# A change to a kernel

A Trainium2 kernel in raw Bass. Each change is traced through the code before it is run; then its result is given, and at the end why.

## The inputs

The reference program's inputs, by name, type and shape:

~~~text
x: float32 [64, 64, 128]
ctx_1024: float32 [64, 64, 128]
mask_SxS2_bk0: bool [64, 64]
L0_xattn_Wq: float32 [128, 128]
L0_xattn_Wk: float32 [128, 128]
L0_xattn_Wv: float32 [128, 128]
L0_xattn_Wo: float32 [128, 128]
L0_ffn_ln_g: float32 [128]
L0_ffn_ln_b: float32 [128]
L0_ffn_Wr: float32 [128, 7]
L0_ffn_W1: float32 [7, 128, 512]
L0_ffn_W3: float32 [7, 128, 512]
L0_ffn_W2: float32 [7, 512, 128]
L0_ffn_W1s: float32 [128, 512]
L0_ffn_W3s: float32 [128, 512]
L0_ffn_W2s: float32 [512, 128]
~~~

## The kernel

This version passes the check below. Parts that the changes do not touch are left out, as marked.

~~~python
from contextlib import ExitStack
import concourse.bass as bass
from concourse import mybir
F32 = mybir.dt.float32
F16 = mybir.dt.float16
BF16 = mybir.dt.bfloat16
I32 = mybir.dt.int32
U32 = mybir.dt.uint32
U8 = mybir.dt.uint8
ALU = mybir.AluOpType
ACT = mybir.ActivationFunctionType
X = mybir.AxisListType.X
P = 128
EPS = 1e-5
CAPACITY_TOKENS = 4 * 256
TOP_K = 2
BANKS = 8
BANK = 512
def at_least(engine, semaphore, value):
    if isinstance(value, int) and value <= 0:
        return
    engine.wait_ge(semaphore, value)
class Chain:
    def __init__(self, engine, semaphore):
        self.engine, self.semaphore, self.count = engine, semaphore, 0
    def then(self, instruction):
        self.count += 1
        instruction.then_inc(self.semaphore, 1)
        self.engine.wait_ge(self.semaphore, self.count)
def xattn_moe(nc, x, ctx, mask, wq, wk, wv, wo, ln_g, ln_b, wr, w1, w3, w2, w1s, w3s, w2s, normed, out):
    B, S, D = x.shape
    T = B * S
    NT = T // P
    H = 16
    HD = D // H
    SCALE = float(HD) ** -0.5
    E, _, F = w1.shape
    FB = F // P
    CAP = -(-5 * CAPACITY_TOKENS * TOP_K // (4 * E))
    EB = -(-CAP // P)
    NB = E * EB
    G = P // 32
    J = H // G
    HH = H // 2
    CH = 4
    NC = NT // CH
    assert S * 2 == P and D == P and HH * S == BANK and NT % (2 * CH) == 0
    x_tiles = x.rearrange("b s d -> (b s) d").rearrange("(t p) d -> p t d", p=P)
# ... lines 49 to 51 left out
    with ExitStack() as stack:
        def sb(name, shape, dtype=F32):
            return stack.enter_context(nc.sbuf_tensor(name, shape, dtype))
        def sem(name):
            return stack.enter_context(nc.semaphore(name))
        bank = [stack.enter_context(nc.psum_tensor(f"bank{i}", [P, BANK], F32)) for i in range(BANKS)]
# ... lines 58 to 60 left out
        w1_sb = sb("w1_sb", [P, E + 1, F])
        w3_sb = sb("w3_sb", [P, E + 1, F])
        w2_sb = sb("w2_sb", [P, E + 1, FB, D])
        g_col = sb("g_col", [P, 1])
        b_col = sb("b_col", [P, 1])
        ident = sb("ident", [P, P])
        q_select = sb("q_select", [P, S], BF16)
        mask_u8 = sb("mask_u8", [P, S], U8)
# ... lines 69 to 71 left out
        slot_mask = sb("slot_mask", [P, J, P], F16)
        j_index = sb("j_index", [P, J, P], I32)
        p_index = sb("p_index", [P, 1], I32)
        p_head = sb("p_head", [P, 1], I32)
        p_head_f = sb("p_head_f", [P, 1])
        x_sb = sb("x_sb", [P, NT, D])
        ctx_sb = sb("ctx_sb", [P, 2, D])
        x1_now = sb("x1_now", [P, 2, D])
        stats_now = sb("stats_now", [P, 2, 6])
        stats_all = sb("stats_all", [P, NT, 6])
        moments = sb("moments", [P, NT, 2])
        rstd = sb("rstd", [P, NT])
        shift = sb("shift", [P, NT])
        newton = sb("newton", [P, NT])
        variance = sb("variance", [P, NT])
        xn = sb("xn", [P, 2, D])
        xc_t = sb("xc_t", [P, 2, 2, P])
        qk_parts = sb("qk_parts", [P, 2, 2, P], F16)
        q_masked = sb("q_masked", [P, 2, 2, G, P], F16)
# ... lines 91 to 103 left out
        CT = TOP_K * NT
# ... lines 105 to 128 left out
        LC = 8
        VALS = 5
# ... lines 131 to 141 left out
        slot_gate = sb("slot_gate", [P, NB])
        from_row = sb("from_row", [P, NB], I32)
        to_row = sb("to_row", [P, NB], I32)
        p_index_f = sb("p_index_f", [P, 1])
        tile_index = sb("tile_index", [P, NT], I32)
        iota_i = sb("iota_i", [P, P], I32)
        zero_rows = sb("zero_rows", [P, D])
        xe = sb("xe", [P, NB, D])
# ... lines 150 to 152 left out
        ye = sb("ye", [P, 2, EB, D])
        x_loaded = [sem("x_loaded0"), sem("x_loaded1")]
        w_loaded = sem("w_loaded")
        small_loaded = sem("small_loaded")
        shared_loaded = sem("shared_loaded")
        experts_loaded = sem("experts_loaded")
        ctx_loaded = [sem("ctx_loaded0"), sem("ctx_loaded1")]
        pool_consts = sem("pool_consts")
        pool_step = sem("pool_step")
        dve_step = sem("dve_step")
        mask_ready = sem("mask_ready")
        w_transposed = sem("w_transposed")
        w_ready = sem("w_ready")
# ... lines 166 to 169 left out
        qk_high = sem("qk_high")
# ... lines 171 to 173 left out
        x_scaled = sem("x_scaled")
        t_scaled = sem("t_scaled")
# ... lines 176 to 217 left out
        COUNT_SLOT = 10
        TABLE_SLOT = 18
        def down_bank(n, k):
            return bank[k][:, 0:P] if n == NC + E - 1 else bank[4 + n % 2][:, k * P:(k + 1) * P]
        block = stack.enter_context(nc.Block())
        FIRST, LAST = -3, NT + 3
        LOOP_FROM, LOOP_TO = 4, NT - 4
        SPLIT = 24
        def pipeline(engine, step, before=None):
            for i in range(FIRST, LOOP_FROM):
                if before and i in before:
                    before[i]()
                step(i, i % 2)
            with engine.Fori(LOOP_FROM // 2, LOOP_TO // 2, 1) as pair:
                step(pair * 2, 0)
                step(pair * 2 + 1, 1)
            for i in range(LOOP_TO, LAST):
                if before and i in before:
                    before[i]()
                step(i, i % 2)
        def live(n):
            return not isinstance(n, int) or 0 <= n < NT
        @block.sync
        def _(sp):
            q = NT // 4
            for n, w in enumerate((wq, wk, wv, wo)):
                sp.dma_start(w_raw[:, n, :], w).then_inc(w_loaded, 16)
            sp.dma_start(x_sb[:, 0:q, :], x_tiles[:, 0:q, :]).then_inc(x_loaded[0], 16)
            for n in range(2):
                sp.dma_start(ctx_sb[:, n, :], ctx_rows[n * P:(n + 1) * P, :]).then_inc(ctx_loaded[n], 16)
                sp.dma_start(mask_u8[n * S:(n + 1) * S, :], mask).then_inc(small_loaded, 16)
            for n in range(1, 4):
                sp.dma_start(x_sb[:, n * q:(n + 1) * q, :], x_tiles[:, n * q:(n + 1) * q, :]).then_inc(x_loaded[1], 16)
            sp.dma_start(g_col[:, :], ln_g.rearrange("(p a) -> p a", a=1)).then_inc(small_loaded, 16)
            sp.dma_start(b_col[:, :], ln_b.rearrange("(p a) -> p a", a=1)).then_inc(small_loaded, 16)
            sp.dma_start(wr_sb[:, :], wr).then_inc(small_loaded, 16)
            sp.dma_start(w1_sb[:, E, :], w1s).then_inc(shared_loaded, 16)
            sp.dma_start(w3_sb[:, E, :], w3s).then_inc(shared_loaded, 16)
            sp.dma_start(w2_sb[:, E, :, :], w2s.rearrange("(f p) d -> p f d", p=P)).then_inc(shared_loaded, 16)
            with sp.Fori(1, NT // 2, 1) as pair:
                for par in range(2):
                    n = pair * 2 + par
                    sp.wait_ge(xc_transposed, n - 1)
                    sp.dma_start(ctx_sb[:, par, :], ctx_rows[bass.ds(n * P, P), :]).then_inc(ctx_loaded[par], 16)
            with sp.Fori(0, NC // 2, 1) as pair:
                n = pair * 2
                for par in range(2):
                    sp.wait_ge(t_ready, n + (par + 1))
                    sp.dma_start(normed_tiles[:, bass.ds((n + par) * CH, CH), :], t_sb[:, par, :, :])\
                      .then_inc(t_stored[par], 16)
            sp.wait_ge(zero_ready, 1)
            sp.dma_start(out[T:T + P, :], zero_rows[:, :]).then_inc(out_stored, 16)
            with sp.Fori(0, NC, 1) as c:
                sp.wait_ge(summed, c + 1)
                sp.dma_start(out_tiles[:, bass.ds(c * CH, CH), :], x_sb[:, bass.ds(c * CH, CH), :]).then_inc(out_stored, 16)
            sp.wait_ge(scattered, 16 * EB * E)
        @block.gpsimd
        def _(pool):
            def const(ins):
                ins.then_inc(pool_step, 1)
            const(pool.memset(ident[:, :], 0.0))
            const(pool.memset(v_block[:], 0.0))
            const(pool.memset(group_mask[:], 0.0))
            const(pool.memset(q_masked[:], 0.0))
            const(pool.memset(upto[:, :], 1.0))
            const(pool.memset(mask_bias[:, :], 0.0))
            pool.wait_ge(pool_step, 6)
            pool.affine_select(out=ident[:, :], in_=ident[:, :], compare_op=ALU.not_equal, fill=1.0, base=0,
                               pattern=[[-1, P]], channel_multiplier=1).then_inc(pool_consts, 1)
            done = [1]
            def apart(ins):
                done[0] += 1
                ins.then_inc(pool_consts, 1)
                pool.wait_ge(pool_consts, done[0])
            pool.wait_ge(pool_consts, 1)
            for half in range(2):
                for par in range(2):
                    for b in range(2):
                        apart(pool.memset(v_block[half * S:(half + 1) * S, par, b, :, half, HD:HD + 1], 1.0))
            for g in range(G):
                apart(pool.memset(group_mask[g * 32:(g + 1) * 32, g, :], 1.0))
            pool.affine_select(out=upto[:, :], in_=upto[:, :], compare_op=ALU.is_ge, fill=0.0, base=0,
                               pattern=[[1, P]], channel_multiplier=-1).then_inc(pool_consts, 1)
            pool.iota(j_index[:], pattern=[[1, J], [0, P]], base=0, channel_multiplier=0).then_inc(pool_consts, 1)
            pool.iota(p_index[:, :], pattern=[[0, 1]], base=0, channel_multiplier=1).then_inc(pool_consts, 1)
            pool.iota(iota_i[:, :], pattern=[[1, P]], base=0, channel_multiplier=0).then_inc(pool_consts, 1)
            pool.iota(tile_index[:, :], pattern=[[1, NT]], base=1, channel_multiplier=0).then_inc(pool_consts, 1)
            pool.memset(ones_b[:, :], 1.0).then_inc(pool_consts, 1)
            pool.memset(zeros[:, :], 0.0).then_inc(pool_consts, 1)
            pool.memset(zero_rows[:, :], 0.0).then_inc(zero_ready, 1)
            def keep_tile(n, par):
                at_least(pool, stats_ready, n + 1)
                pool.tensor_copy(x_sb[:, bass.ds(n, 1), :].rearrange("p a d -> p (a d)"), x1_now[:, par, :])
                pool.tensor_copy(stats_all[:, bass.ds(n, 1), :].rearrange("p a d -> p (a d)"), stats_now[:, par, :])\
                    .then_inc(x1_kept, 1)
            with pool.Fori(0, NT // 2, 1) as pair:
                keep_tile(pair * 2, 0)
                keep_tile(pair * 2 + 1, 1)
            pool.wait_ge(table_ready, 1)
            for par in range(2):
                pool.wait_ge(t_stored[par], 16 * (NC // 2))
            for e in range(E):
                for k in range(EB):
                    s = e * EB + k
                    pool.indirect_dma_start(xe[:, s, :], None, normed,
                                            bass.IndirectOffsetOnAxis(ap=from_row[:, s:s + 1].bitcast(U32), axis=0))\
                        .then_inc(gathered[e], 16)
            pool.wait_ge(out_stored, 16 * (NC + 1))
            for e in range(E):
                at_least(pool, scattered, 16 * EB * e)
                for k in range(EB):
                    s = e * EB + k
                    pool.wait_ge(ye_ready, s + 1)
                    pool.indirect_dma_start(out, bass.IndirectOffsetOnAxis(ap=to_row[:, s:s + 1].bitcast(U32), axis=0),
                                            ye[:, e % 2, k, :], None, compute_op=ALU.add).then_inc(scattered, 16)
        POOL_CONSTS = 1 + 8 + G + 1 + 4 + 2
        @block.tensor
        def _(pe):
            pe.wait_ge(pool_consts, 1)
            pe.wait_ge(w_loaded, 64)
            for n in range(4):
                ins = pe.transpose(bank[0][:, n * P:(n + 1) * P], w_raw[:, n, :], ident[:, :])
            ins.then_inc(w_transposed, 1)
            pe.wait_ge(pool_consts, POOL_CONSTS)
            pe.wait_ge(mask_ready, 1)
            pe.wait_ge(w_ready, 1)
            def transpose_inputs(n, par):
                at_least(pe, qk_low, n)
                pe.wait_ge(ctx_loaded[par], (n // 2 + 1) * 16 if isinstance(n, int) else (n - par) * 8 + 16)
                at_least(pe, xn_ready, n + 1)
                pe.transpose(bank[2][:, 0:P], xn[:, par, :], ident[:, :])
                pe.transpose(bank[2][:, P:2 * P], ctx_sb[:, par, :], ident[:, :]).then_inc(xc_transposed, 1)
            def project_qk(n, par):
                at_least(pe, xc_ready, n + 1)
                pe.matmul(bank[2][:, 2 * P:3 * P], w_t[:, 0, :], xc_t[:, par, 0, :], start=True, stop=True)
                pe.matmul(bank[2][:, 3 * P:4 * P], w_t[:, 1, :], xc_t[:, par, 1, :], start=True, stop=True)\
                  .then_inc(qk_projected, 1)
            def project_v(n, par):
                at_least(pe, v_placed, n * 2)
                for b in range(2):
                    for half in range(2):
                        ins = pe.matmul(bank[3][half * S:(half + 1) * S, b * P:(b + 1) * P],
                                        xc_t[:, par, 1, b * S:(b + 1) * S], w_t[:, 2, :], start=True, stop=True)
                ins.then_inc(v_projected, 1)
            def score(n, par, half):
                if half == 0:
                    at_least(pe, qk_masked, n + 1)
                    at_least(pe, q_high_spread, n + 1)
                at_least(pe, shift_ready, n * 2 + (half - 1))
                for b in range(2):
                    pe.matmul(bank[half][b * S:(b + 1) * S, :], q_select[:, :],
                              mask_bias[:, :].unsqueeze(1).to_broadcast([P, HH, S]), start=True, stop=False)
                for gl in range(2):
                    for m, (qp, kp) in enumerate(((0, 0), (0, 1), (1, 0))):
                        for b in range(2):
                            ins = pe.matmul(bank[half][b * S:(b + 1) * S, gl * J * S:(gl + 1) * J * S],
                                            q_masked[:, par, qp, half * 2 + gl, b * S:(b + 1) * S],
                                            k_masked[:, par, kp, :, b * S:(b + 1) * S],
                                            start=False, stop=(gl == 1 and m == 2))
                ins.then_inc(scored, 1)
            def transpose_probs(n, par, half):
                at_least(pe, exp_ready, n * 2 + (half + 1))
                at_least(pe, p_copied, n * 2 + (half - 1))
                for c in range(HH // 2):
                    ins = pe.transpose(bank[4 + half][:, c * P:(c + 1) * P],
                                       probs[:, par, half, c * P:(c + 1) * P], ident[:, :])
                ins.then_inc(p_transposed, 1)
            def weigh_values(n, par, half):
# ... lines 386 to 389 left out
                W = 2 * (HD + 1)
# ... lines 391 to 398 left out
            def transpose_att(n):
                at_least(pe, att_ready, n + 1)
                at_least(pe, x1_ready, n)
                pe.transpose(bank[7][:, 0:P], att[:, :, :].rearrange("p h d -> p (h d)"), ident[:, :])\
                  .then_inc(att_transposed, 1)
            def project_out(n):
                at_least(pe, att_copied, n + 1)
                pe.matmul(bank[7][:, P:2 * P], att_t[:, :], w_t[:, 3, :], start=True, stop=True)\
                  .then_inc(att_projected, 1)
            def step(i, par):
                if live(i + 1):
                    project_qk(i + 1, 1 - par)
                if live(i):
                    score(i, par, 0)
                if live(i + 2):
                    transpose_inputs(i + 2, par)
                if live(i - 1):
                    transpose_probs(i - 1, 1 - par, 0)
                if live(i - 2):
                    transpose_att(i - 2)
                if live(i - 1):
                    transpose_probs(i - 1, 1 - par, 1)
                if live(i):
                    score(i, par, 1)
                if live(i - 1):
                    weigh_values(i - 1, 1 - par, 0)
                if live(i - 2):
                    project_out(i - 2)
                if live(i - 1):
                    weigh_values(i - 1, 1 - par, 1)
                if live(i + 1):
                    project_v(i + 1, 1 - par)
            pipeline(pe, step)
            def to_hidden(c):
                pe.wait_ge(t_ready, c + 1)
                at_least(pe, h_ready, c - 1)
                for k in range(CH):
                    ins = pe.transpose(bank[5 + c % 2][:, k * P:(k + 1) * P], t_sb[:, c % 2, k, :], ident[:, :])
                ins.then_inc(t_transposed, 1)
            def route(c):
                pe.wait_ge(h_ready, c + 1)
                at_least(pe, logits_ready, c)
                for k in range(CH):
                    t = c * CH + k
                    ins = pe.matmul(bank[7][:, k * E:(k + 1) * E], h_t[:, t * P:(t + 1) * P], wr_sb[:, :],
                                    start=True, stop=True)
                ins.then_inc(routed, 1)
            def count_choices():
                pe.wait_ge(onehot_ready, 1)
                flat = one_hot_b[:, :, :].rearrange("p c e -> p (c e)")
                pe.matmul(bank[6][:, 0:CT * E], upto[:, :], flat, start=True, stop=True)
                pe.matmul(bank[7][:, 0:CT * E], ones_b[:, :], flat, start=True, stop=True).then_inc(counted, 1)
            def fill_table(part):
                pe.wait_ge(carried_ready, part + 1)
                for ct in range(part * LC, (part + 1) * LC):
                    half = ct // LC % 2
                    ins = pe.matmul(bank[6][:, 0:VALS * NB], at_lane[:, half, ct % LC, :],
                                    carried[:, half, ct % LC, :, :].rearrange("p v n -> p (v n)"),
                                    start=(ct == 0), stop=(ct == CT - 1))
                ins.then_inc(tabled, 1)
            def up(n, f, e, rhs):
                at_least(pe, gated_ready, n * FB + (f - 1))
                a, width = 2 * (f % 2), rhs.shape[1]
                pe.matmul(bank[a][:, 0:width], w1_sb[:, e, f * P:(f + 1) * P], rhs, start=True, stop=True)
                pe.matmul(bank[a + 1][:, 0:width], w3_sb[:, e, f * P:(f + 1) * P], rhs, start=True, stop=True)\
                  .then_inc(up_done, 1)
            def down(n, k, e, tiles):
                if k >= tiles:
                    return
# ... lines 468 to 475 left out
            def shared_slot(n, f):
                up(n, f, E, h_t[:, n * CH * P:(n + 1) * CH * P])
                if n:
                    down(n - 1, f, E, CH)
# ... lines 480 to 497 left out
            def transpose_slots(e):
                pe.wait_ge(gathered[e], 16 * EB)
                at_least(pe, xe_ready, e)
                for k in range(EB):
                    ins = pe.transpose(bank[7][:, k * P:(k + 1) * P], xe[:, e * EB + k, :], ident[:, :])
                ins.then_inc(xe_transposed, 1)
            pe.wait_ge(experts_loaded, 48 * E)
            transpose_slots(0)
            for e in range(E):
                pe.wait_ge(xe_ready, e + 1)
# ... lines 508 to 515 left out
        def _(act):
            act.wait_ge(w_transposed, 1)
            act.activation(w_t[:, :, :], bank[0][:, :].rearrange("p (n m) -> p n m", n=4), ACT.Copy).then_inc(w_ready, 1)
            def normalise(n, par):
                if isinstance(n, int) and n in (0, NT // 4):
                    act.wait_ge(x_scaled, 1 + n // (NT // 4))
                at_least(act, xc_transposed, n - 1)
                act.activation(xn[:, par, :], x_sb[:, bass.ds(n, 1), :].rearrange("p a d -> p (a d)"), ACT.Identity,
                               scale=rstd[:, bass.ds(n, 1)], bias=shift[:, bass.ds(n, 1)]).then_inc(xn_ready, 1)
            def copy_inputs(n, par):
                at_least(act, xc_transposed, n + 1)
                act.activation(xc_t[:, par, :, :], bank[2][:, 0:2 * P].rearrange("p (a n) -> p a n", a=2), ACT.Copy)\
                   .then_inc(xc_ready, 1)
            def copy_att(n):
                at_least(act, att_transposed, n + 1)
                act.activation(att_t[:, :], bank[7][:, 0:P], ACT.Copy).then_inc(att_copied, 1)
            def copy_probs(n, half):
                at_least(act, p_transposed, n * 2 + (half + 1))
                at_least(act, att_summed, n * 2 + (half - 1))
                act.activation(probs_t[:, half, :, :], bank[4 + half][:, :].rearrange("p (c n) -> p c n", n=P), ACT.Copy)\
                   .then_inc(p_copied, 1)
            def high_parts(n):
                at_least(act, qk_projected, n + 1)
                at_least(act, qk_masked, n)
                act.activation(qk_parts[:, 0, :, :], bank[2][:, 2 * P:4 * P].rearrange("p (a n) -> p a n", a=2), ACT.Copy)\
                   .then_inc(qk_high, 1)
            def spread_q_high(n, par):
                at_least(act, scored, n * 2 - 2)
                at_least(act, qk_high, n + 1)
                for g in range(G):
                    rows = slice(g * 32, (g + 1) * 32)
                    ins = act.activation(q_masked[rows, par, 0, g, :], qk_parts[rows, 0, 0, :], ACT.Copy)
                ins.then_inc(q_high_spread, 1)
            def exponentials(n, par, half):
                at_least(act, shift_ready, n * 2 + (half + 1))
                act.activation(probs[:, par, half, :], shifted[:, half, :, :].rearrange("p h k -> p (h k)"), ACT.Exp,
                               scale=SCALE).then_inc(exp_ready, 1)
            def place_values(n, par):
                at_least(act, v_projected, n + 1)
                for half in range(2):
# ... lines 556 to 559 left out
                    ins.then_inc(v_placed, 1)
            def step(i, par):
                if live(i + 1):
                    high_parts(i + 1)
                if live(i - 1):
                    exponentials(i - 1, 1 - par, 1)
                if live(i + 1):
                    spread_q_high(i + 1, 1 - par)
                if live(i + 2):
                    copy_inputs(i + 2, par)
                if live(i - 1):
                    copy_probs(i - 1, 0)
                if live(i - 2):
                    copy_att(i - 2)
                if live(i):
                    place_values(i, par)
                if live(i - 1):
                    copy_probs(i - 1, 1)
                if live(i + 3):
                    normalise(i + 3, 1 - par)
                if live(i):
                    exponentials(i, par, 0)
            def load_experts():
                for e in range(E):
                    act.dma_start(w1_sb[:, e, :], w1[e]).then_inc(experts_loaded, 16)
                    act.dma_start(w3_sb[:, e, :], w3[e]).then_inc(experts_loaded, 16)
                    act.dma_start(w2_sb[:, e, :, :], w2[e].rearrange("(f p) d -> p f d", p=P)).then_inc(experts_loaded, 16)
            pipeline(act, step, {0: load_experts})
            def normalise_chunk(c):
                if c * CH in (0, SPLIT):
                    act.wait_ge(t_scaled, 1 + (c * CH) // SPLIT)
                at_least(act, t_transposed, c - 1)
                at_least(act, t_stored[c % 2], c // 2 * 16)
                for t in range(c * CH, (c + 1) * CH):
                    ins = act.activation(t_sb[:, c % 2, t % CH, :], x_sb[:, t, :], ACT.Identity,
                                         scale=rstd[:, t:t + 1], bias=shift[:, t:t + 1])
                ins.then_inc(t_ready, 1)
            def silu_slot(n, f, width):
                act.wait_ge(up_done, n * FB + (f + 1))
                at_least(act, gated_ready, n * FB + (f - 1))
                act.activation(silu[:, f % 2, 0:width], bank[2 * (f % 2)][:, 0:width], ACT.Silu)\
                   .then_inc(silu_ready, 1)
# ... lines 602 to 620 left out
        def _(dve):
            chain = Chain(dve, dve_step)
            then = chain.then
            def inverse_root(out_, v, scratch):
                then(dve.tensor_scalar(out_.bitcast(I32), v.bitcast(I32), 1, None, ALU.logical_shift_right))
                then(dve.tensor_scalar(out_.bitcast(I32), out_.bitcast(I32), -1.0, float(0x5f3759df), ALU.mult, ALU.add))
                for _ in range(3):
                    then(dve.tensor_tensor(scratch, out_, out_, ALU.mult))
                    then(dve.tensor_tensor(scratch, scratch, v, ALU.mult))
                    then(dve.tensor_scalar(scratch, scratch, -0.5, 1.5, ALU.mult, ALU.add))
                    then(dve.tensor_tensor(out_, out_, scratch, ALU.mult))
            dve.wait_ge(pool_step, 6)
            dve.wait_ge(small_loaded, 16 * 5)
            then(dve.tensor_scalar(mask_bias[0:S, :], mask_u8[0:S, :], -1.0, 1e9 / SCALE, ALU.add, ALU.mult))
            then(dve.tensor_reduce(row_any[:, :], mask_u8[:, :], X, ALU.max))
            dve.wait_ge(pool_consts, POOL_CONSTS)
            then(dve.tensor_copy(q_select[:, :], ident[:, 0:S]))
            then(dve.tensor_scalar(p_head[:, :], p_index[:, :], 3, J - 1, ALU.logical_shift_right, ALU.bitwise_and))
            then(dve.tensor_copy(p_head_f[:, :], p_head[:, :]))
            dve.tensor_scalar(slot_mask[:, :, :], j_index[:, :, :], p_head_f[:, 0:1], None, ALU.is_equal)\
               .then_inc(mask_ready, 1)
            dve.wait_ge(mask_ready, 1)
            def moments_of(tiles):
                even, odd = stats_all[:, tiles, 1], stats_all[:, tiles, 4]
                mean, var, scratch = moments[:, tiles, 0], moments[:, tiles, 1], newton[:, tiles]
                then(dve.tensor_tensor(var, stats_all[:, tiles, 2], stats_all[:, tiles, 5], ALU.add))
                then(dve.tensor_tensor(scratch, even, odd, ALU.subtract))
                then(dve.tensor_tensor(scratch, scratch, scratch, ALU.mult))
                then(dve.scalar_tensor_tensor(out=var, in0=scratch, scalar=D / 4.0, in1=var, op0=ALU.mult, op1=ALU.add))
                then(dve.tensor_scalar(var, var, 1.0 / D, None, ALU.mult))
                then(dve.tensor_tensor(scratch, even, odd, ALU.add))
                then(dve.tensor_scalar(mean, scratch, 0.5, None, ALU.mult))
            def scale_and_shift(tiles, factor, constant):
                then(dve.tensor_scalar(variance[:, tiles], moments[:, tiles, 1], factor, constant, ALU.mult, ALU.add))
                inverse_root(rstd[:, tiles], variance[:, tiles], newton[:, tiles])
                return dve.scalar_tensor_tensor(out=shift[:, tiles], in0=moments[:, tiles, 0], scalar=-1.0,
                                                in1=rstd[:, tiles], op0=ALU.mult, op1=ALU.mult)
            def scale_inputs(first, last, loads):
                dve.wait_ge(x_loaded[loads], 16 * (loads * 2 + 1))
                for n in range(first, last):
                    ins = dve.bn_stats(stats_all[:, n, :], x_sb[:, n, :])
                then(ins)
                tiles = slice(first, last)
                moments_of(tiles)
                scale_and_shift(tiles, 1.0, EPS).then_inc(x_scaled, 1)
            scale_inputs(0, NT // 4, 0)
            def find_max(n, half):
                at_least(dve, scored, n * 2 + (half + 1))
                at_least(dve, shift_ready, n * 2 + (half - 1))
                dve.tensor_reduce(row_max[:, half, :], bank[half][:, :].rearrange("p (h k) -> p h k", k=S), X, ALU.max)\
                   .then_inc(max_ready, 1)
            def subtract_max(n, half):
                at_least(dve, max_ready, n * 2 + (half + 1))
                at_least(dve, exp_ready, n * 2 + (half - 1))
                dve.tensor_tensor(shifted[:, half, :, :], bank[half][:, :].rearrange("p (h k) -> p h k", k=S),
                                  row_max[:, half, :].unsqueeze(2).to_broadcast([P, HH, S]), ALU.subtract)\
                   .then_inc(shift_ready, 1)
            def low_parts(n):
                at_least(dve, qk_high, n + 1)
                at_least(dve, qk_masked, n)
                dve.tensor_tensor(qk_parts[:, 1, :, :], bank[2][:, 2 * P:4 * P].rearrange("p (a n) -> p a n", a=2),
                                  qk_parts[:, 0, :, :], ALU.subtract).then_inc(qk_low, 1)
            def spread_q_low(n, par):
                at_least(dve, scored, n * 2 - 2)
                at_least(dve, qk_low, n + 1)
                dve.tensor_tensor(q_masked[:, par, 1, :, :], qk_parts[:, 1, 0, :].unsqueeze(1).to_broadcast([P, G, P]),
                                  group_mask[:, :, :], ALU.mult)
            def spread_k(n, par):
                dve.tensor_tensor(k_masked[:, par, :, :, :],
                                  qk_parts[:, :, 1, :].unsqueeze(2).to_broadcast([P, 2, J, P]),
                                  slot_mask[:, :, :].unsqueeze(1).to_broadcast([P, 2, J, P]), ALU.mult)\
                   .then_inc(qk_masked, 1)
            sums = bank[6][:, 0:H * (HD + 1)].rearrange("p (h d) -> p h d", d=HD + 1)
            def read_sums(n):
                at_least(dve, att_summed, n * 2 + 2)
                at_least(dve, att_ready, n)
                dve.tensor_scalar(att_sum[:, :], sums[:, :, HD], 1e-9, None, ALU.max).then_inc(att_step, 1)
            def invert_sums(n):
                dve.wait_ge(att_step, n * 2 + 1)
                dve.reciprocal(att_inv[:, :], att_sum[:, :]).then_inc(att_step, 1)
            def divide_by_sums(n):
                dve.wait_ge(att_step, n * 2 + 2)
                dve.scalar_tensor_tensor(out=att[:, :, :], in0=sums[:, :, 0:HD], scalar=row_any[:, 0:1],
                                         in1=att_inv[:, :].unsqueeze(2).to_broadcast([P, H, HD]),
                                         op0=ALU.mult, op1=ALU.mult).then_inc(att_ready, 1)
            def add_residual(n, par):
                at_least(dve, att_projected, n + 1)
                at_least(dve, x1_kept, n - 1)
                dve.tensor_tensor(x1_now[:, par, :], x_sb[:, bass.ds(n, 1), :].rearrange("p a d -> p (a d)"),
                                  bank[7][:, P:2 * P], ALU.add).then_inc(x1_ready, 1)
            def take_stats(n, par):
                at_least(dve, x1_ready, n + 1)
                dve.bn_stats(stats_now[:, par, :], x1_now[:, par, :]).then_inc(stats_ready, 1)
            def step(i, par):
                if live(i - 3):
                    add_residual(i - 3, 1 - par)
                if live(i - 2):
                    read_sums(i - 2)
                if live(i + 1):
                    low_parts(i + 1)
                if live(i - 2):
                    invert_sums(i - 2)
                if live(i + 1):
                    spread_q_low(i + 1, 1 - par)
                if live(i - 2):
                    divide_by_sums(i - 2)
                if live(i + 1):
                    spread_k(i + 1, 1 - par)
                if live(i):
                    find_max(i, 0)
                if live(i - 3):
                    take_stats(i - 3, 1 - par)
                if live(i):
                    subtract_max(i, 0)
                    find_max(i, 1)
                    subtract_max(i, 1)
            def scale_tokens(first, last):
                dve.wait_ge(x1_kept, last)
                moments_of(slice(first, last))
                scale_and_shift(slice(first, last), 1.0 + EPS, EPS * EPS).then_inc(t_scaled, 1)
            pipeline(dve, step, {-1: lambda: scale_inputs(NT // 4, NT, 1), NT + 1: lambda: scale_tokens(0, SPLIT)})
            scale_tokens(SPLIT, NT)
            def scale_chunk(c):
                dve.wait_ge(t_transposed, c + 1)
                dve.tensor_scalar(h_t[:, c * CH * P:(c + 1) * CH * P], bank[5 + c % 2][:, :], g_col[:, 0:1],
                                  b_col[:, 0:1], ALU.mult, ALU.add).then_inc(h_ready, 1)
            def keep_logits(c):
                dve.wait_ge(routed, c + 1)
                dve.tensor_copy(logits[:, c * CH:(c + 1) * CH, :],
                                bank[7][:, 0:CH * E].rearrange("p (k e) -> p k e", k=CH)).then_inc(logits_ready, 1)
# ... lines 751 to 760 left out
            def choose(c):
                then(dve.tensor_tensor(eq[:, :, :], eq[:, :, :], by_index[:, :].unsqueeze(1).to_broadcast(spread), ALU.mult))
                then(dve.tensor_reduce(pick[:, :], eq[:, :, :], X, ALU.max))
                then(dve.tensor_tensor(one_hot[:, c * NT:(c + 1) * NT, :], eq[:, :, :],
                                       pick[:, :].unsqueeze(2).to_broadcast(spread), ALU.is_equal))
            def pass_choices():
                dve.tensor_copy(one_hot_b[:, :, :], one_hot[:, :, :]).then_inc(onehot_ready, 1)
                dve.tensor_tensor(gate_d[:, :], top[:, 1, :], top[:, 0, :], ALU.subtract).then_inc(gate_exp_in, 1)
            def index_tables():
                then(dve.tensor_copy(e_index[:, :], iota_i[:, 0:E]))
                then(dve.tensor_scalar(by_index[:, :], e_index[:, :], -1.0, float(E), ALU.mult, ALU.add))
                for c in range(TOP_K):
                    then(dve.tensor_copy(vals[:, c * NT:(c + 1) * NT, 0], tile_index[:, :]))
                then(dve.tensor_copy(p_index_f[:, :], p_index[:, :]))
                then(dve.tensor_copy(vals[:, :, 1], p_index_f[:, 0:1].to_broadcast([P, CT])))
                then(dve.tensor_copy(lane[:, :], iota_i[:, :]))
                then(dve.tensor_copy(blocks[:, :], iota_i[:, 0:NB]))
            def sum_tiles(experts):
                if 0 in experts:
                    dve.wait_ge(counted, 1)
                    then(dve.tensor_copy(totals[:, :, :], bank[7][:, 0:CT * E].rearrange("p (c e) -> p c e", e=E)))
                for e in experts:
                    ins = dve.tensor_tensor_scan(running[:, :, e], totals[:, :, e], zeros[:, :], 0.0, ALU.add, ALU.add)
                then(ins)
            def place_choices():
                then(dve.tensor_tensor(running[:, :, :], running[:, :, :], totals[:, :, :], ALU.subtract))
                then(dve.tensor_tensor(place[:, :, :], bank[6][:, 0:CT * E].rearrange("p (c e) -> p c e", e=E),
                                       running[:, :, :], ALU.add))
            def rank_choices():
                then(dve.tensor_tensor(place[:, :, :], place[:, :, :], one_hot[:, :, :], ALU.mult))
                then(dve.tensor_reduce(rank[:, :], place[:, :, :], X, ALU.add))
            def name_experts():
                then(dve.tensor_tensor(running[:, :, :], one_hot[:, :, :],
                                       e_index[:, :].unsqueeze(1).to_broadcast([P, CT, E]), ALU.mult))
                then(dve.tensor_reduce(expert[:, :], running[:, :, :], X, ALU.add))
# ... lines 796 to 807 left out
            def weigh_choices():
                dve.wait_ge(gate_exp, 1)
                then(dve.tensor_scalar(gate_d[:, :], gate_e[:, :], 1.0, None, ALU.add))
                then(dve.reciprocal(gates[:, 0, :], gate_d[:, :]))
                then(dve.tensor_tensor(gates[:, 1, :], gate_e[:, :], gates[:, 0, :], ALU.mult))
            def split_gates():
                flat = gates[:, :, :].rearrange("p c t -> p (c t)")
                then(dve.tensor_copy(vals[:, :, 2], flat))
                then(dve.tensor_tensor(gate_rest[:, :], flat, vals[:, :, 2], ALU.subtract))
                then(dve.tensor_copy(vals[:, :, 3], gate_rest[:, :]))
                then(dve.tensor_tensor(gate_rest[:, :], gate_rest[:, :], vals[:, :, 3], ALU.subtract))
                then(dve.tensor_copy(vals[:, :, 4], gate_rest[:, :]))
# ... lines 820 to 831 left out
            def read_table():
# ... lines 833 to 843 left out
                then(dve.tensor_tensor(slot_gate[:, :], table[:, 2, :], table[:, 3, :], ALU.add))
                dve.tensor_tensor(slot_gate[:, :], slot_gate[:, :], table[:, 4, :], ALU.add).then_inc(table_ready, 1)
            def gate_slot(n, f, width):
                dve.wait_ge(silu_ready, n * FB + (f + 1))
                at_least(dve, down_done, down_count(n - 1))
                dve.tensor_tensor(gated[:, n % 2, f, 0:width], silu[:, f % 2, 0:width],
                                  bank[2 * (f % 2) + 1][:, 0:width], ALU.mult).then_inc(gated_ready, 1)
            def down_count(units):
                return min(units, NC) * CH + max(units - NC, 0) * EB
            def add_shared(n):
                dve.wait_ge(down_done, down_count(n + 1))
                rows = x_sb[:, n * CH:(n + 1) * CH, :]
                dve.tensor_tensor(rows, rows, bank[4 + n % 2][:, :].rearrange("p (k d) -> p k d", k=CH), ALU.add)\
                   .then_inc(summed, 1)
            scale_chunk(0)
            scale_chunk(1)
            index_tables()
            for f in range(FB):
# ... lines 862 to 906 left out
            def scale_slots(e):
                dve.wait_ge(xe_transposed, e + 1)
                at_least(dve, up_done, (NC + e - 1) * FB)
                dve.tensor_scalar(xe_t[:, e % 2, :, :], bank[7][:, 0:EB * P].rearrange("p (k n) -> p k n", k=EB),
                                  g_col[:, 0:1], b_col[:, 0:1], ALU.mult, ALU.add).then_inc(xe_ready, 1)
            def gate_output(e, k):
                n = NC + e
                dve.wait_ge(down_done, down_count(n) + k + 1)
                at_least(dve, scattered, 16 * EB * (e - 1))
                s = e * EB + k
                dve.tensor_scalar(ye[:, e % 2, k, :], down_bank(n, k), slot_gate[:, s:s + 1], None,
                                  ALU.mult).then_inc(ye_ready, 1)
            def gate_outputs(e):
                for k in range(EB):
                    gate_output(e, k)
# ... lines 922 to 935 left out
def kernel(x, ctx_1024, mask_SxS2_bk0, L0_xattn_Wq, L0_xattn_Wk, L0_xattn_Wv, L0_xattn_Wo, L0_ffn_ln_g, L0_ffn_ln_b,
# ... lines 937 to 945 left out
    for name, a in zip(names, given):
        a = np.ascontiguousarray(a)
        arrays[f"in_{name}"] = a
        args.append(nc.dram_tensor(f"in_{name}", a.shape, mybir.dt.from_np(a.dtype), kind="ExternalInput").ap())
    B, S, D = x.shape
    normed = nc.dram_tensor("normed", (B * S, D), F32, kind="Internal").ap()
    out = nc.dram_tensor("out_rows", (B * S + P, D), F32, kind="ExternalOutput").ap()
# ... lines 953 to 956 left out
~~~

## The check

Each version is built for the chip and then run in the instruction-level simulator with its race detector on. The run must end, and the outputs must be finite and agree with the reference within bounds. A version can fail by a data race, a semaphore race, a deadlock, NaN or inf, wrong values, a read of memory that it has not written, or a refusal by the build. The simulator fills memory that was never written with NaN and refuses most reads of bytes that still belong to an earlier tile.

## Change 1, to the kernel above

~~~diff
--- before.py
+++ after.py
@@ -79,7 +79,8 @@
         x1_now = sb("x1_now", [P, 2, D])
         stats_now = sb("stats_now", [P, 2, 6])
         stats_all = sb("stats_all", [P, NT, 6])
-        moments = sb("moments", [P, NT, 2])
+        sq_sum = sb("sq_sum", [P, NT])
+        mean2 = sb("mean2", [P, NT])
         rstd = sb("rstd", [P, NT])
         shift = sb("shift", [P, NT])
         newton = sb("newton", [P, NT])
@@ -153,6 +154,7 @@
         ye = sb("ye", [P, 2, EB, D])
         x_loaded = [sem("x_loaded0"), sem("x_loaded1")]
         w_loaded = sem("w_loaded")
+        mask_loaded = sem("mask_loaded")
         small_loaded = sem("small_loaded")
         shared_loaded = sem("shared_loaded")
         experts_loaded = sem("experts_loaded")
@@ -228,6 +230,8 @@
                 if before and i in before:
                     before[i]()
                 step(i, i % 2)
+            if before and LOOP_FROM in before:
+                before[LOOP_FROM]()
             with engine.Fori(LOOP_FROM // 2, LOOP_TO // 2, 1) as pair:
                 step(pair * 2, 0)
                 step(pair * 2 + 1, 1)
@@ -240,12 +244,13 @@
         @block.sync
         def _(sp):
             q = NT // 4
+            sp.dma_start(x_sb[:, 0:q, :], x_tiles[:, 0:q, :]).then_inc(x_loaded[0], 16)
             for n, w in enumerate((wq, wk, wv, wo)):
                 sp.dma_start(w_raw[:, n, :], w).then_inc(w_loaded, 16)
-            sp.dma_start(x_sb[:, 0:q, :], x_tiles[:, 0:q, :]).then_inc(x_loaded[0], 16)
+            for n in range(2):
+                sp.dma_start(mask_u8[n * S:(n + 1) * S, :], mask).then_inc(mask_loaded, 16)
             for n in range(2):
                 sp.dma_start(ctx_sb[:, n, :], ctx_rows[n * P:(n + 1) * P, :]).then_inc(ctx_loaded[n], 16)
-                sp.dma_start(mask_u8[n * S:(n + 1) * S, :], mask).then_inc(small_loaded, 16)
             for n in range(1, 4):
                 sp.dma_start(x_sb[:, n * q:(n + 1) * q, :], x_tiles[:, n * q:(n + 1) * q, :]).then_inc(x_loaded[1], 16)
             sp.dma_start(g_col[:, :], ln_g.rearrange("(p a) -> p a", a=1)).then_inc(small_loaded, 16)
@@ -259,6 +264,9 @@
                     n = pair * 2 + par
                     sp.wait_ge(xc_transposed, n - 1)
                     sp.dma_start(ctx_sb[:, par, :], ctx_rows[bass.ds(n * P, P), :]).then_inc(ctx_loaded[par], 16)
+            sp.dma_start(w1_sb[:, 0:E, :], w1.rearrange("e d f -> d e f")).then_inc(experts_loaded, 16)
+            sp.dma_start(w3_sb[:, 0:E, :], w3.rearrange("e d f -> d e f")).then_inc(experts_loaded, 16)
+            sp.dma_start(w2_sb[:, 0:E, :, :].rearrange("p e f d -> p (e f) d"), w2.rearrange("e (f p) d -> p (e f) d", p=P)).then_inc(experts_loaded, 16)
             with sp.Fori(0, NC // 2, 1) as pair:
                 n = pair * 2
                 for par in range(2):
@@ -276,20 +284,20 @@
             def const(ins):
                 ins.then_inc(pool_step, 1)
             const(pool.memset(ident[:, :], 0.0))
+            pool.wait_ge(pool_step, 1)
+            pool.affine_select(out=ident[:, :], in_=ident[:, :], compare_op=ALU.not_equal, fill=1.0, base=0,
+                               pattern=[[-1, P]], channel_multiplier=1).then_inc(pool_consts, 1)
             const(pool.memset(v_block[:], 0.0))
             const(pool.memset(group_mask[:], 0.0))
             const(pool.memset(q_masked[:], 0.0))
             const(pool.memset(upto[:, :], 1.0))
             const(pool.memset(mask_bias[:, :], 0.0))
             pool.wait_ge(pool_step, 6)
-            pool.affine_select(out=ident[:, :], in_=ident[:, :], compare_op=ALU.not_equal, fill=1.0, base=0,
-                               pattern=[[-1, P]], channel_multiplier=1).then_inc(pool_consts, 1)
             done = [1]
             def apart(ins):
                 done[0] += 1
                 ins.then_inc(pool_consts, 1)
                 pool.wait_ge(pool_consts, done[0])
-            pool.wait_ge(pool_consts, 1)
             for half in range(2):
                 for par in range(2):
                     for b in range(2):
@@ -338,8 +346,6 @@
             for n in range(4):
                 ins = pe.transpose(bank[0][:, n * P:(n + 1) * P], w_raw[:, n, :], ident[:, :])
             ins.then_inc(w_transposed, 1)
-            pe.wait_ge(pool_consts, POOL_CONSTS)
-            pe.wait_ge(mask_ready, 1)
             pe.wait_ge(w_ready, 1)
             def transpose_inputs(n, par):
                 at_least(pe, qk_low, n)
@@ -360,6 +366,8 @@
                                         xc_t[:, par, 1, b * S:(b + 1) * S], w_t[:, 2, :], start=True, stop=True)
                 ins.then_inc(v_projected, 1)
             def score(n, par, half):
+                if isinstance(n, int) and n == 0 and half == 0:
+                    pe.wait_ge(mask_ready, 1)
                 if half == 0:
                     at_least(pe, qk_masked, n + 1)
                     at_least(pe, q_high_spread, n + 1)
@@ -501,7 +509,7 @@
                 for k in range(EB):
                     ins = pe.transpose(bank[7][:, k * P:(k + 1) * P], xe[:, e * EB + k, :], ident[:, :])
                 ins.then_inc(xe_transposed, 1)
-            pe.wait_ge(experts_loaded, 48 * E)
+            pe.wait_ge(experts_loaded, 48)
             transpose_slots(0)
             for e in range(E):
                 pe.wait_ge(xe_ready, e + 1)
@@ -517,8 +525,8 @@
             act.wait_ge(w_transposed, 1)
             act.activation(w_t[:, :, :], bank[0][:, :].rearrange("p (n m) -> p n m", n=4), ACT.Copy).then_inc(w_ready, 1)
             def normalise(n, par):
-                if isinstance(n, int) and n in (0, NT // 4):
-                    act.wait_ge(x_scaled, 1 + n // (NT // 4))
+                if isinstance(n, int) and n == 0:
+                    act.wait_ge(x_scaled, 1)
                 at_least(act, xc_transposed, n - 1)
                 act.activation(xn[:, par, :], x_sb[:, bass.ds(n, 1), :].rearrange("p a d -> p (a d)"), ACT.Identity,
                                scale=rstd[:, bass.ds(n, 1)], bias=shift[:, bass.ds(n, 1)]).then_inc(xn_ready, 1)
@@ -579,12 +587,7 @@
                     normalise(i + 3, 1 - par)
                 if live(i):
                     exponentials(i, par, 0)
-            def load_experts():
-                for e in range(E):
-                    act.dma_start(w1_sb[:, e, :], w1[e]).then_inc(experts_loaded, 16)
-                    act.dma_start(w3_sb[:, e, :], w3[e]).then_inc(experts_loaded, 16)
-                    act.dma_start(w2_sb[:, e, :, :], w2[e].rearrange("(f p) d -> p f d", p=P)).then_inc(experts_loaded, 16)
-            pipeline(act, step, {0: load_experts})
+            pipeline(act, step, {LOOP_FROM: lambda: act.wait_ge(x_scaled, 2)})
             def normalise_chunk(c):
                 if c * CH in (0, SPLIT):
                     act.wait_ge(t_scaled, 1 + (c * CH) // SPLIT)
@@ -621,16 +624,38 @@
         def _(dve):
             chain = Chain(dve, dve_step)
             then = chain.then
-            def inverse_root(out_, v, scratch):
-                then(dve.tensor_scalar(out_.bitcast(I32), v.bitcast(I32), 1, None, ALU.logical_shift_right))
-                then(dve.tensor_scalar(out_.bitcast(I32), out_.bitcast(I32), -1.0, float(0x5f3759df), ALU.mult, ALU.add))
-                for _ in range(3):
+            def newton_steps(out_, v, scratch, steps):
+                for _ in range(steps):
                     then(dve.tensor_tensor(scratch, out_, out_, ALU.mult))
-                    then(dve.tensor_tensor(scratch, scratch, v, ALU.mult))
-                    then(dve.tensor_scalar(scratch, scratch, -0.5, 1.5, ALU.mult, ALU.add))
-                    then(dve.tensor_tensor(out_, out_, scratch, ALU.mult))
+                    then(dve.scalar_tensor_tensor(out=scratch, in0=scratch, scalar=-0.5, in1=v, op0=ALU.mult, op1=ALU.mult))
+                    then(dve.scalar_tensor_tensor(out=out_, in0=scratch, scalar=1.5, in1=out_, op0=ALU.add, op1=ALU.mult))
+            def start_scales(tiles, factor, constant):
+                even, odd = stats_all[:, tiles, 1], stats_all[:, tiles, 4]
+                scratch, root = newton[:, tiles], rstd[:, tiles].bitcast(I32)
+                dve.tensor_tensor(sq_sum[:, tiles], stats_all[:, tiles, 2], stats_all[:, tiles, 5], ALU.add)
+                dve.tensor_tensor(mean2[:, tiles], even, odd, ALU.add)
+                then(dve.tensor_tensor(scratch, even, odd, ALU.subtract))
+                then(dve.tensor_tensor(scratch, scratch, scratch, ALU.mult))
+                then(dve.scalar_tensor_tensor(out=sq_sum[:, tiles], in0=scratch, scalar=D / 4.0, in1=sq_sum[:, tiles],
+                                              op0=ALU.mult, op1=ALU.add))
+                then(dve.tensor_scalar(variance[:, tiles], sq_sum[:, tiles], factor / D, constant, ALU.mult, ALU.add))
+                then(dve.tensor_scalar(root, variance[:, tiles].bitcast(I32), 1, None, ALU.logical_shift_right))
+                then(dve.tensor_scalar(root, root, -1.0, float(0x5f3759df), ALU.mult, ALU.add))
+            def finish_scales(tiles):
+                newton_steps(rstd[:, tiles], variance[:, tiles], newton[:, tiles], 3)
+                return dve.scalar_tensor_tensor(out=shift[:, tiles], in0=mean2[:, tiles], scalar=-0.5,
+                                                in1=rstd[:, tiles], op0=ALU.mult, op1=ALU.mult)
+            def input_stats(first, last):
+                for n in range(first, last):
+                    ins = dve.bn_stats(stats_all[:, n, :], x_sb[:, n, :])
+                then(ins)
+            Q = NT // 4
+            dve.wait_ge(x_loaded[0], 16)
+            input_stats(0, Q)
+            start_scales(slice(0, Q), 1.0, EPS)
+            finish_scales(slice(0, Q)).then_inc(x_scaled, 1)
             dve.wait_ge(pool_step, 6)
-            dve.wait_ge(small_loaded, 16 * 5)
+            dve.wait_ge(mask_loaded, 16 * 2)
             then(dve.tensor_scalar(mask_bias[0:S, :], mask_u8[0:S, :], -1.0, 1e9 / SCALE, ALU.add, ALU.mult))
             then(dve.tensor_reduce(row_any[:, :], mask_u8[:, :], X, ALU.max))
             dve.wait_ge(pool_consts, POOL_CONSTS)
@@ -640,30 +665,6 @@
             dve.tensor_scalar(slot_mask[:, :, :], j_index[:, :, :], p_head_f[:, 0:1], None, ALU.is_equal)\
                .then_inc(mask_ready, 1)
             dve.wait_ge(mask_ready, 1)
-            def moments_of(tiles):
-                even, odd = stats_all[:, tiles, 1], stats_all[:, tiles, 4]
-                mean, var, scratch = moments[:, tiles, 0], moments[:, tiles, 1], newton[:, tiles]
-                then(dve.tensor_tensor(var, stats_all[:, tiles, 2], stats_all[:, tiles, 5], ALU.add))
-                then(dve.tensor_tensor(scratch, even, odd, ALU.subtract))
-                then(dve.tensor_tensor(scratch, scratch, scratch, ALU.mult))
-                then(dve.scalar_tensor_tensor(out=var, in0=scratch, scalar=D / 4.0, in1=var, op0=ALU.mult, op1=ALU.add))
-                then(dve.tensor_scalar(var, var, 1.0 / D, None, ALU.mult))
-                then(dve.tensor_tensor(scratch, even, odd, ALU.add))
-                then(dve.tensor_scalar(mean, scratch, 0.5, None, ALU.mult))
-            def scale_and_shift(tiles, factor, constant):
-                then(dve.tensor_scalar(variance[:, tiles], moments[:, tiles, 1], factor, constant, ALU.mult, ALU.add))
-                inverse_root(rstd[:, tiles], variance[:, tiles], newton[:, tiles])
-                return dve.scalar_tensor_tensor(out=shift[:, tiles], in0=moments[:, tiles, 0], scalar=-1.0,
-                                                in1=rstd[:, tiles], op0=ALU.mult, op1=ALU.mult)
-            def scale_inputs(first, last, loads):
-                dve.wait_ge(x_loaded[loads], 16 * (loads * 2 + 1))
-                for n in range(first, last):
-                    ins = dve.bn_stats(stats_all[:, n, :], x_sb[:, n, :])
-                then(ins)
-                tiles = slice(first, last)
-                moments_of(tiles)
-                scale_and_shift(tiles, 1.0, EPS).then_inc(x_scaled, 1)
-            scale_inputs(0, NT // 4, 0)
             def find_max(n, half):
                 at_least(dve, scored, n * 2 + (half + 1))
                 at_least(dve, shift_ready, n * 2 + (half - 1))
@@ -736,9 +737,17 @@
                     subtract_max(i, 1)
             def scale_tokens(first, last):
                 dve.wait_ge(x1_kept, last)
-                moments_of(slice(first, last))
-                scale_and_shift(slice(first, last), 1.0 + EPS, EPS * EPS).then_inc(t_scaled, 1)
-            pipeline(dve, step, {-1: lambda: scale_inputs(NT // 4, NT, 1), NT + 1: lambda: scale_tokens(0, SPLIT)})
+                start_scales(slice(first, last), 1.0 + EPS, EPS * EPS)
+                finish_scales(slice(first, last)).then_inc(t_scaled, 1)
+            def other_stats(n):
+                if n == 1:
+                    dve.wait_ge(x_loaded[1], 16 * 3)
+                input_stats(n * Q, (n + 1) * Q)
+            others = slice(Q, NT)
+            pipeline(dve, step, {-1: lambda: other_stats(1), 0: lambda: other_stats(2), 1: lambda: other_stats(3),
+                                 2: lambda: start_scales(others, 1.0, EPS),
+                                 3: lambda: finish_scales(others).then_inc(x_scaled, 1),
+                                 NT + 1: lambda: scale_tokens(0, SPLIT)})
             scale_tokens(SPLIT, NT)
             def scale_chunk(c):
                 dve.wait_ge(t_transposed, c + 1)
@@ -855,6 +864,7 @@
                 rows = x_sb[:, n * CH:(n + 1) * CH, :]
                 dve.tensor_tensor(rows, rows, bank[4 + n % 2][:, :].rearrange("p (k d) -> p k d", k=CH), ALU.add)\
                    .then_inc(summed, 1)
+            dve.wait_ge(small_loaded, 16 * 3)
             scale_chunk(0)
             scale_chunk(1)
             index_tables()
~~~

### Trace

1. The hunks in order:
 - `moments` is replaced by `sq_sum` and `mean2`, both [P, NT]; the size is the same.
 - Semaphore `mask_loaded` is added.
 - `pipeline` gains a hook before its Fori.
 - SP: the first x quarter moves to the front, and the mask DMAs use `mask_loaded`.
 - SP: three merged expert DMAs follow the ctx loop.
 - Pool: `affine_select` on `ident` moves ahead of five memsets, and `pool.wait_ge(pool_consts, 1)` goes.
 - PE: the POOL_CONSTS and `mask_ready` waits leave the prologue; `mask_ready` is now waited in `score(0, ·, 0)`.
 - PE: the experts wait becomes 48.
 - ACT: the second `x_scaled` wait moves to the hook, and `load_experts` goes.
 - DVE: the statistics are rewritten, the first quarter comes before `dve.wait_ge(pool_step, 6)`, and the others are spread over steps -1 to 3.
 - DVE: `small_loaded` is waited at 48 before `scale_chunk(0)`.

2. Semaphore totals. `mask_loaded` gets two DMAs, 32, and the wait is 32. `small_loaded` gets g, b and wr, 48, and the wait is 48. `x_loaded[0]` gets 16 and `x_loaded[1]` 48, waited at exactly 16 and `16 * 3`. `experts_loaded` gets 3 × 16 = 48. Every wait asks for the full sum, so no partial DMA completion can satisfy one early. `wr_sb` is read by PE in `route`, after `h_ready`, which DVE increments only past the `small_loaded` wait. `g_col` and `b_col` are first used in `scale_chunk`, also past it.

3. Expert DMA shapes. `w1_sb[:, 0:E, :]` is [128, E, F] and the source "d e f" matches. For w2 the e stride is F·D = FB·P·D and the f stride is P·D, so (e f) merges. The SBUF slice keeps partitions in dim 0. Slot E is disjoint from 0:E. SP reaches these after the ctx loop, whose waits need only PE progress, and PE needs `experts_loaded` only after the pipeline. No cycle arises.

4. Pool head. The `ident` memset raises `pool_step` to 1, Pool waits for 1, and `affine_select` then rewrites `ident` and raises `pool_consts` to 1. The next `pool_consts` increment follows `pool.wait_ge(pool_step, 6)` on the same queue. The first `apart` waits for 2, which needs both the select and its own memset. The dropped wait is therefore absorbed. PE's wait for 1 covers `ident`, yet it now says nothing about `v_block`, `group_mask`, `q_masked`, `upto` or `mask_bias`.

5. DVE statistics. `sq_sum` and `mean2` are written without a chain step, and the third instruction is chained. VectorE is strict FIFO by the Trainium skill's TensorE page, so the chained increment on the later instruction follows both. `sq_sum` is read two chain steps later and `mean2` much later. Algebra: variance = sq_sum · factor/D + constant, as before. The Newton update is out·(1.5 − 0.5·out²·v), the same. Shift is −0.5·(even+odd)·rstd = −mean·rstd. The mathematics agrees.

6. Spread statistics. `start_scales(others)` runs before step 2 and `finish_scales(others)` before step 3. Could Pool overwrite `stats_all` meanwhile? `keep_tile(0)` needs `stats_ready` 1, from `take_stats(0)` inside step 3, and it writes tile 0 only. ACT before its loop has normalised up to n = 3 + 3 = 6. If NT is 32, Q is 8 and tile 6 is in the first quarter; the hook wait for `x_scaled` 2 precedes n = 7. DVE steps up to 2 do not depend on ACT passing that hook: ACT has issued all of step 3 by then. That rules out a deadlock here.

7. Removed PE wait, first consumer: `score(0)` reads `mask_bias`, `q_select`, `q_masked` and `k_masked`. The new `pe.wait_ge(mask_ready, 1)` covers them, since DVE increments `mask_ready` after `dve.wait_ge(pool_consts, POOL_CONSTS)`. `upto` and `ones_b` come far later on PE.

8. Second consumer: ACT's writes into Pool-initialised memory. `place_values(0)` in ACT step 0 presumably writes `v_block` (its lines are partly left out). In that step `high_parts(1)` comes first and waits `qk_masked` ≥ 1, which is `spread_k(0)` on DVE, after `mask_ready`. The `v_block` memsets are thereby ordered before it.

9. Third consumer: `q_masked`. Pool writes it whole with `const(pool.memset(q_masked[:], 0.0))`, the fourth `pool_step` increment, now issued after `affine_select`. ACT writes `q_masked[rows, par, 0, g, :]` in `spread_q_high`. Running ACT by hand from the start:
 - It waits `w_transposed` 1 (PE after `pool_consts` 1 and `w_loaded` 64) and copies `w_t`.
 - Step -3: `normalise(0)` waits `x_scaled` 1.
 - Step -2: `copy_inputs(0)` waits `xc_transposed` 1, then `normalise(1)`; `at_least` of 0 is empty.
 - Step -1: `high_parts(0)` waits `qk_projected` 1, and its `qk_masked` 0 is empty. `spread_q_high(0, 0)` has `scored` −2, empty, and `qk_high` 1, its own engine.

10. Does any of those waits carry `pool_step` 4? `x_scaled` 1 is incremented by `finish_scales(slice(0, Q))`, which now stands before `dve.wait_ge(pool_step, 6)`; DVE had waited only `x_loaded[0]` and its own chain. `xc_transposed` 1 comes from PE after `ctx_loaded[0]` and `xn_ready` 1, with `qk_low` 0 empty. `qk_projected` 1 comes from PE after `xc_ready` 1. PE's only Pool wait is `pool_consts` 1, whose increment comes before the `q_masked` memset in Pool's program. On PE, `mask_ready` is waited only in step 0, after `project_qk(0)` in step -1. No path exists.

11. Before the change, two paths closed this: PE's POOL_CONSTS wait before the pipeline, and DVE's `pool_step` 6 wait ahead of `x_scaled`. Both are gone. The Pool memset and ACT's `q_masked[rows, 0, 0, g, :]` write for n = 0 cover the same bytes with nothing between them. On likely timing the memset finishes first, because ACT sits behind DMAs, transposes and statistics, so values would probably be right; order by elapsed time is still no ordering. The Trainium skill's overview states that engines run in parallel and synchronise only through semaphores.

12. Other `q_masked` writers: `spread_q_low(0)` on DVE follows `pool_step` 6. `spread_q_high(1)` in ACT step 0 follows `high_parts(1)` and its `qk_masked` 1. Only n = 0 is exposed.

13. Weighing. Counts, shapes and arithmetic hold, and no cycle was found. The one fault is the unordered write pair on `q_masked` between Pool's memset and ACT's first `spread_q_high`, present on every schedule as a missing order and met in the prologue. The forecast is a data race report.

Verdict before the run: it fails with a data race (chance of passing: 8 in 100).

### Result

The version failed with a data race.

~~~text
RaceCondition: Single-core race (core 0)
WRITE(q_masked) without proper synchronization with prior op WRITE(q_masked) which is Pool instruction #10, but this WRITE is only synchronized with Pool instructions through #7.
Prior Instruction I-166 :  PL Memset out=[dt.float16@q_masked_set:[[2048, 128], [1, 2048]]] mode=Const constant=0  update:S[pool_step]++1
Current Instruction I-1918 : ACT Activation wait:S[qk_high]>=1 out=[dt.float16@q_masked_set:[[2048, 32], [1, 128]]] in=[dt.float16@qk_parts_set:[[512, 32], [1, 128]], 0, 1, 0] func=ActivationFunctionType.Copy 
~~~

## Trying a fix

Steps 9 to 11 found this: I-166 is Pool's `q_masked` memset, Pool instruction #10; I-1918 is ACT's `spread_q_high(0, 0)` write after `qk_high` 1, ordered only through Pool #7. ACT needs `pool_step` 6 before step -1; only this first write lacks it.

~~~diff
--- before.py
+++ after.py
@@ -588,5 +588,5 @@
                 if live(i):
                     exponentials(i, par, 0)
-            pipeline(act, step, {LOOP_FROM: lambda: act.wait_ge(x_scaled, 2)})
+            pipeline(act, step, {-1: lambda: act.wait_ge(pool_step, 6), LOOP_FROM: lambda: act.wait_ge(x_scaled, 2)})
             def normalise_chunk(c):
                 if c * CH in (0, SPLIT):
~~~

The hook runs before `high_parts(0)` and `spread_q_high(0, 0)`, and `pool_step` 6 is its full total, so it covers all six memsets. Pool raises it without waiting on another engine, so no cycle forms. The moved `ident` select and early transposes stay. The risk is a second fault that this early stop hid, in the merged expert DMAs or the spread statistics; the recount finds none, so passing is likely. Chance of passing: 88 in 100.

The patched version passed the check.

The pass confirms that order from `pool_step` to ACT's first `q_masked` write was what the detector missed; the patched version was not run on a chip. The patch cures the fault. "ACT needs `pool_step` 6" asks for too much: the `q_masked` memset is the fourth increment, so 4 would do. Waiting for 6 also holds ACT's step -1 behind two further memsets; a wait inside `spread_q_high` for n = 0 would leave `high_parts(0)` free.

## Why change 1 failed

The rule is the one of the Trainium skill's overview: engines run in parallel and synchronise only through semaphores, so writes by two engines to the same bytes need a chain of waits between them. Before the change, PE's two prologue waits, on POOL_CONSTS and on `mask_ready`, and DVE's `pool_step` wait ahead of `x_scaled` supplied it. So did PE's wait for `pool_consts` 1, which ACT meets through `w_transposed`: the `ident` select that raises it stood after `pool.wait_ge(pool_step, 6)`. The change moved that select ahead of the `q_masked` memset.

On a chip the order is missing too. A late memset would zero the high query parts of tile 0. ACT sits behind DMAs and transposes, so a bad run may be rare; not run.

The trace in hindsight. The forecast before the first run was right, and for the real cause. Steps 9 and 10 decided it: ACT's waits followed one by one to `pool_consts` 1, short of `pool_step` 4.

Step 11 undercounts: "two paths closed this". `pe.wait_ge(mask_ready, 1)` in PE's prologue was a third, because `mask_ready` follows DVE's POOL_CONSTS wait. A fourth ran from Pool's `pool_step` 6 wait through the old `ident` select, `pool_consts` 1 and PE's transposes to ACT's `w_transposed` wait. Restoring only the two that step 11 names is therefore not the only way to restore the order. The other recounted numbers hold: `q_masked` is the fourth `pool_step` increment, `normalise` reaches n = 6 before the loop, and 32, 48 and 48 match their waits.

Step 8 rests on left-out lines of `place_values`, as it says, and step 6 on an assumed NT of 32. The patched version keeps the statistics, merged loads and hooks, so the check accepts them together; it settles nothing about the chip.

To carry over. When a prologue wait is removed or an increment is moved ahead of one, list every buffer that another engine initialises and follow the first writer on each other engine, not only the readers, back to a semaphore raised after that initialisation.
